# A change to a kernel

A Trainium2 kernel in Tile for eight cores. Each change is traced through the code before it is run; then its result is given, and at the end why.

## The inputs

From the reference program:

~~~python
kernel_name = 'mk_decoder_preln_d1_seqx_r8_6a9439'
~~~

The reference program's inputs, by name, type and shape, before any split over the cores:

~~~text
x: bfloat16 [4, 256, 128]
ctx_1024: bfloat16 [4, 64, 128]
L0_attn_w_qkv: bfloat16 [128, 384]
L0_attn_ln_w: bfloat16 [128]
L0_attn_w_proj: bfloat16 [128, 128]
L0_xattn_ln_gamma: bfloat16 [128]
L0_xattn_ln_beta: bfloat16 [128]
L0_xattn_w_q: bfloat16 [128, 1024]
L0_xattn_w_kv: bfloat16 [128, 2048]
L0_xattn_w_out: bfloat16 [1024, 128]
L0_xattn_b_out: bfloat16 [128]
L0_xattn_gate: bfloat16 [1]
L0_ffn_router_w: bfloat16 [16, 128]
L0_ffn_bias: bfloat16 [16]
L0_ffn_gate_w: bfloat16 [16, 128, 128]
L0_ffn_up_w: bfloat16 [16, 128, 128]
L0_ffn_down_w: bfloat16 [16, 128, 128]
L0_ffn_sh_gate_w: bfloat16 [128, 256]
L0_ffn_sh_up_w: bfloat16 [128, 256]
L0_ffn_sh_down_w: bfloat16 [256, 128]
~~~

## The kernel

This version passes the check below.

~~~python
import ml_dtypes
import numpy as np
import concourse.bass as bass
import concourse.tile as tile
from concourse import mybir
DP = ("core_a", "core_b", "hbm")
F32 = mybir.dt.float32
F32R = mybir.dt.float32r
F16 = mybir.dt.float16
BF = mybir.dt.bfloat16
I32 = mybir.dt.int32
ALU = mybir.AluOpType
ACT = mybir.ActivationFunctionType
AX = mybir.AxisListType
def input_shard_spec():
    return {
        "x": (("core_a", "core_b"), "hbm", None),
        "ctx_1024": (("core_a", "core_b"), None, None),
    }
def _consts():
    p = np.arange(128)
    mask_t = np.where((p[:, None] % 32) > np.arange(32)[None, :], -1e30, 0.0)
    mask_s = np.where(np.arange(32)[None, :] > (p[:, None] % 32), -1e30, 0.0)
    ones_bd = (p[:, None] // 32 == (np.arange(128)[None, :] // 8) % 4).astype(np.float64)
    blk2 = (p[:, None] // 64 == np.arange(2)[None, :]).astype(np.float64)
    c = np.concatenate([mask_t, mask_s, ones_bd, blk2], axis=1)
    return np.ascontiguousarray(c.astype(ml_dtypes.bfloat16))
def kernel(tc: tile.TileContext, ins: dict, outs: list) -> None:
    nc = tc.nc
    sp = nc.sync
    P = 128
    cst = nc.inline_tensor(_consts(), name="kconsts")
    low = nc.inline_tensor(
        np.ascontiguousarray(np.broadcast_to(np.r_[-2.0 - np.arange(16) * 2.0**-19, 3e38], (128, 17)).astype(np.float32)), name="klow"
    )
    with tc.sbuf_pool(name="sb", bufs=1) as sb, tc.psum_pool(name="ps", bufs=1) as ps:
        def st(shape, dt, name):
            return sb.tile(list(shape), dt, name=name)
        def bank(i, shape, dt, name):
            return ps.tile(list(shape), dt, name=name, tag="b%d" % i)
        mine = st([P, 128], BF, "mine")
        every = st([P, 8, 128], BF, "every")
        ET = mybir.EngineType
        with tc.manual_schedule(engines={ET.PE, ET.DVE, ET.Activation, ET.Pool, ET.SP}):
            _body(tc, nc, ins, st, bank, cst, low, mine)
        with tc.collective(replica_groups=[list(range(8))], shared_outs=[every[:]], sems=1) as cc:
            (recv,) = cc.sems
            cc.remote_dma_broadcast_einops(every[:], mine[:], remote_sem=recv, repeat="R (q i) f -> S (R q) i f", sizes={"i": 8})
            cc.wait_inc(recv, 16, acquire=[every[:]])
        sp.dma_start(out=outs[0][:, :, :].flatten_outer_dims().rearrange("(p i) f -> p i f", i=8), in_=every[:])
def _body(tc, nc, ins, st, bank, cst, low, mine):
    P = 128
    pe, act, dve, pool, sp = nc.tensor, nc.scalar, nc.vector, nc.gpsimd, nc.sync
    x_sb = st([P, 128], BF, "x_sb")
    wqkv = st([P, 384], BF, "wqkv")
    ctx = st([64, 128], BF, "ctx")
    cs_t = st([P, 194], BF, "cs_t")
    lnw = st([P, 128], BF, "lnw")
    wkv = st([P, 2048], BF, "wkv")
    wq2 = st([P, 1024], BF, "wq2")
    wp = st([P, 128], BF, "wp")
    wo2 = st([P, 8, 128], BF, "wo2")
    gb = st([P, 2], BF, "gb")
    gate = st([P, 1], BF, "gate")
    bo = st([P, 1], BF, "bo")
    rw = st([16, 128], BF, "rw")
    rbias = st([P, 16], BF, "rbias")
    masked = st([P, 17], F32, "masked")
    gw = st([P, 18, 128], BF, "gw")
    uw = st([P, 18, 128], BF, "uw")
    dw = st([P, 18, 128], BF, "dw")
    sp.dma_start(out=x_sb[:], in_=ins["x"][:, :, :].flatten_outer_dims())
    act.dma_start(out=wqkv[:], in_=ins["L0_attn_w_qkv"][:, :])
    sp.dma_start(out=ctx[:], in_=ins["ctx_1024"][:, :, :].flatten_outer_dims())
    act.dma_start(out=lnw[:], in_=ins["L0_attn_ln_w"][:].unsqueeze(0).broadcast_to([P, 128]))
    sp.dma_start(out=cs_t[:], in_=cst[:, :])
    sp.dma_start(out=wkv[:], in_=ins["L0_xattn_w_kv"][:, :])
    sp.dma_start(out=wq2[:], in_=ins["L0_xattn_w_q"][:, :])
    sp.dma_start(out=wp[:], in_=ins["L0_attn_w_proj"][:, :])
    sp.dma_start(out=wo2[:], in_=ins["L0_xattn_w_out"][:, :].rearrange("(j p) n -> p j n", p=128))
    sp.dma_start(out=gw[:, 16:18, :], in_=ins["L0_ffn_sh_gate_w"][:, :].rearrange("d (s f) -> d s f", s=2))
    sp.dma_start(out=uw[:, 16:18, :], in_=ins["L0_ffn_sh_up_w"][:, :].rearrange("d (s f) -> d s f", s=2))
    sp.dma_start(out=gw[:, 0:16, :], in_=ins["L0_ffn_gate_w"][:, :, :].rearrange("e d f -> d e f"))
    sp.dma_start(out=uw[:, 0:16, :], in_=ins["L0_ffn_up_w"][:, :, :].rearrange("e d f -> d e f"))
    sp.dma_start(out=dw[:, 16:18, :], in_=ins["L0_ffn_sh_down_w"][:, :].rearrange("(s f) d -> f s d", s=2))
    sp.dma_start(out=dw[:, 0:16, :], in_=ins["L0_ffn_down_w"][:, :, :].rearrange("e f d -> f e d"))
    ident_t = st([P, 128], BF, "ident")
    id16_t = st([P, 128], F16, "id16")
    onesf = st([P, 128], BF, "onesf")
    kh = st([P, 4, 136], F16, "kh")
    kl = st([P, 4, 136], F16, "kl")
    vh = st([P, 128], F16, "vh")
    sel = st([P, 4, 4, 32], F16, "sel")
    qh = st([P, 4, 160], F16, "qh")
    ql = st([P, 4, 160], F16, "ql")
    dve.memset(onesf[:], 1.0)
    pool.affine_select(
        out=ident_t[:], in_=onesf[:], pattern=[[-1, 128]], compare_op=ALU.is_equal, fill=0.0, base=0, channel_multiplier=1
    )
    pool.tensor_copy(id16_t[:], ident_t[:])
    ident, id16, ones = ident_t[:], id16_t[:], onesf[:]
    c5 = st([P, 4], F32, "c5")
    dve.memset(c5[:, 1:2], 1e-10)
    dve.memset(c5[:, 2:3], -0.5)
    for t in (kh, qh, kl, ql):
        dve.memset(t[:].rearrange("p a x -> p (a x)").bitcast(F32), 0.0)
    dve.tensor_copy(sel[:], id16_t[:].rearrange("p (g k) -> p g k", k=32).unsqueeze(2).broadcast_to([P, 4, 4, 32]))
    pool.dma_start(out=rw[:], in_=ins["L0_ffn_router_w"][:, :])
    pool.dma_start(out=gate[:], in_=ins["L0_xattn_gate"][:].unsqueeze(0).broadcast_to([P, 1]))
    pool.dma_start(out=gb[:, 0:1], in_=ins["L0_xattn_ln_gamma"][:].unsqueeze(1))
    pool.dma_start(out=gb[:, 1:2], in_=ins["L0_xattn_ln_beta"][:].unsqueeze(1))
    w2 = st([P, 128], F32, "w2")
    pool.tensor_tensor(out=w2[:], in0=lnw[:], in1=lnw[:], op=ALU.mult)
    pool.dma_start(out=rbias[:], in_=ins["L0_ffn_bias"][:].unsqueeze(0).broadcast_to([P, 16]))
    mask_t = cs_t[:, 0:32]
    mask_s = cs_t[:, 32:64]
    ones_bd = cs_t[:, 64:192]
    blk2 = cs_t[:, 192:194]
    act.preload_act_table_set("natural_log_exp_and_others")
    def kview(t):
        return t[:, :, 0:128].rearrange("p a (r e) -> p a r e", e=32)[:, :, :, 0:8]
    def qview(t):
        return t[:, :, 0:32]
    def kflat(t, a):
        return t[:].rearrange("p a x -> p (a x)")[:, a * 128:(a + 1) * 128]
    fill_rhs = ones.unsqueeze(1).broadcast_to([P, 2, 128])
    wcount = [0]
    def warm(n, b, m=128):
        t = bank(b, [P, 256], F32, "warm%d" % wcount[0])
        wcount[0] += 1
        for k in range(n):
            pe.matmul(t[0:m, :], ones[:, 0:m], fill_rhs, start=True, stop=True)
    warm(8, 7)
    xT_ps = bank(0, [P, 128], BF, "xT_ps")
    pe.transpose(xT_ps[:], x_sb[:], ident)
    xT = st([P, 128], BF, "xT")
    dve.tensor_copy(xT[:], xT_ps[:])
    warm(1, 7)
    cs_ps, csb, qkv = {}, {}, {}
    for c, o, cb, qb in (("k", 128, 2, 1), ("q", 0, 4, 5), ("v", 256, 6, 0)):
        cs_t2 = bank(cb, [P, 128], F32, "cs_" + c)
        qkv_t = bank(qb, [P, 128], F32, "qkv_" + c)
        cs_ps[c], qkv[c] = cs_t2, qkv_t
        pe.matmul(cs_t2[:], ones, wqkv[:, o:o + 128], start=True, stop=True)
        pe.matmul(qkv_t[:], xT[:], wqkv[:, o:o + 128], start=True, stop=True)
        csb[c] = st([P, 128], F32, "csb_" + c)
        act.copy(csb[c][:], cs_t2[:])
    cT_ps = bank(2, [P, 64], BF, "cT_ps")
    pe.transpose(cT_ps[:], ctx[:], ident[0:64, 0:64])
    cT = st([P, 64], BF, "cT")
    ST = [bank(3, [P, 256], F32, "STa"), bank(7, [P, 256], F32, "STb")]
    for t in ST:
        pe.matmul(t[:], ident, mask_t.unsqueeze(1).broadcast_to([P, 8, 32]), start=True, stop=False)
    warm(4, 4)
    stt = st([P, 6], F32, "stt")
    mv = st([P, 2], F32, "mv")
    nmu = st([P, 1], F32, "nmu")
    epsp = st([P, 1], F32, "epsp")
    kc = st([P, 128], F32, "kc")
    qc = st([P, 128], F32, "qc")
    vc = st([P, 128], F32, "vc")
    ss = st([P, 2], F32, "ss")
    ssq = st([P, 1], F32, "ssq")
    junk = st([P, 2, 128], F32, "junk")
    dve.bn_stats(stt[:], x_sb[:])
    dve.bn_aggr(mv[:], stt[:])
    dve.tensor_scalar(out=nmu[:], in0=mv[:, 0:1], scalar1=-1.0, scalar2=None, op0=ALU.mult)
    dve.tensor_scalar(out=epsp[:], in0=mv[:, 1:2], scalar1=1e-5, scalar2=1e-6, op0=ALU.add, op1=ALU.mult)
    dve.tensor_scalar(out=ss[:, 1:2], in0=mv[:, 1:2], scalar1=1e-5, scalar2=128.0 * (1.0 - 1e-6), op0=ALU.add, op1=ALU.mult)
    def center(dst, c):
        dve.scalar_tensor_tensor(out=dst[:], in0=csb[c][:], scalar=nmu[:], in1=qkv[c][:], op0=ALU.mult, op1=ALU.add)
    lnk = st([P, 2], F32, "lnk")
    lnq = st([P, 1], F32, "lnq")
    rk = st([P, 2], F32, "rk")
    rq = st([P, 1], F32, "rq")
    center(kc, "k")
    act.activation(out=junk[:, 1, :], in_=kc[:], func=ACT.Square, accum_out=ss[:, 0:1])
    center(qc, "q")
    dve.scalar_tensor_tensor(out=junk[:, 0, :], in0=qc[:], scalar=1.0, in1=qc[:], op0=ALU.mult, op1=ALU.mult, accum_out=ssq[:])
    act.activation(out=lnk[:], in_=ss[:], func=ACT.Ln, bias=epsp[:], scale=1.0 / 128)
    act.activation(out=lnq[:], in_=ssq[:], func=ACT.Ln, bias=epsp[:], scale=1.0 / 128)
    act.activation(out=rk[:], in_=lnk[:], func=ACT.Exp, scale=-0.5)
    act.activation(out=rq[:], in_=lnq[:], func=ACT.Exp, scale=-0.5)
    kw = st([P, 128], F32, "kw")
    center(vc, "v")
    dve.scalar_tensor_tensor(out=kw[:], in0=kc[:], scalar=float(8.0**-0.5), in1=w2[:], op0=ALU.mult, op1=ALU.mult)
    kr = "p (r a d) -> p a r d"
    qr = "p (r e) -> p r e"
    kw_v = kw[:].rearrange(kr, r=4, a=4)
    dve.tensor_scalar(out=kview(kh), in0=kw_v, scalar1=rk[:, 0:1], scalar2=None, op0=ALU.mult)
    act.activation(out=qview(qh), in_=qc[:].rearrange(qr, r=4), func=ACT.Copy, scale=rq[:])
    act.activation(out=vh[:], in_=vc[:], func=ACT.Copy, scale=rk[:, 1:2])
    kn = st([P, 128], F32, "kn")
    qn = st([P, 128], F32, "qn")
    dve.tensor_scalar(out=kn[:], in0=kw[:], scalar1=rk[:, 0:1], scalar2=None, op0=ALU.mult)
    dve.tensor_copy(cT[:], cT_ps[:])
    dve.tensor_tensor(out=kview(kl), in0=kn[:].rearrange(kr, r=4, a=4), in1=kview(kh), op=ALU.subtract)
    pool.tensor_scalar(out=qn[:], in0=qc[:], scalar1=rq[:], scalar2=None, op0=ALU.mult)
    pool.tensor_tensor(out=qview(ql), in0=qn[:].rearrange(qr, r=4), in1=qview(qh), op=ALU.subtract)
    pool.dma_start(out=bo[:], in_=ins["L0_xattn_b_out"][:].unsqueeze(1))
    pool.dma_start(out=masked[:], in_=low[:, :])
    def gv(t):
        return t[:].rearrange("p g (a k) -> p a g k", k=32)
    def pv(t, o):
        return t[:, o:o + 4, :].rearrange("p a (g k) -> p a g k", k=32)
    S = [bank(1, [P, 256], F32, "Sa"), None]
    thk_ps = bank(0, [P, 4, 128], F16, "thk_ps")
    tlk_ps = bank(2, [P, 4, 128], F16, "tlk_ps")
    kTh = st([P, 4, 128], F16, "kTh")
    qTh = st([P, 4, 128], F16, "qTh")
    kTl = st([P, 4, 128], F16, "kTl")
    qTl = st([P, 4, 128], F16, "qTl")
    mask_s8 = mask_s.unsqueeze(1).broadcast_to([P, 8, 32])
    pe.matmul(S[0][:], ident, mask_s8, start=True, stop=False)
    warm(1, 6)
    thq_ps = bank(4, [P, 4, 128], F16, "thq_ps")
    def transpose4(dst, src):
        for a in range(4):
            pe.transpose(dst[:, a, :], kflat(src, a), id16)
    transpose4(thk_ps, kh)
    transpose4(thq_ps, qh)
    transpose4(tlk_ps, kl)
    k2_ps = bank(5, [P, 8, 64], F32, "k2_ps")
    def k2_mm(lo, hi):
        for j in range(lo, hi):
            pe.matmul(k2_ps[:, j, :], wkv[:, 128 * j:128 * j + 128], cT[:], start=True, stop=True)
    k2_mm(0, 4)
    tlq_ps = bank(6, [P, 4, 128], F16, "tlq_ps")
    transpose4(tlq_ps, ql)
    k2_mm(4, 8)
    k2 = st([P, 8, 64], F16, "k2")
    v2 = st([P, 8, 64], F16, "v2")
    tg = st([P, 2], F32, "tg")
    bt = st([P, 1], F16, "bt")
    wsum = st([P, 1], F32, "wsum")
    wpc = st([P, 128], F16, "wpc")
    dve.tensor_copy(gv(kTh), pv(thk_ps, 0))
    dve.tensor_copy(gv(qTh), pv(thq_ps, 0))
    act.activation(out=tg[:, 0:1], in_=gate[:], func=ACT.Exp, scale=2.0)
    act.copy(gv(kTl), pv(tlk_ps, 0))
    dve.tensor_copy(gv(qTl), pv(tlq_ps, 0))
    act.activation(out=k2[:], in_=k2_ps[:], func=ACT.Copy, scale=0.125)
    act.activation(out=junk[:, 0, :], in_=wp[:], func=ACT.Copy, scale=-1.0 / 128, accum_out=wsum[:])
    S[1] = bank(0, [P, 256], F32, "Sb")
    pe.matmul(S[1][:], ident, mask_s8, start=True, stop=False)
    def gcols(g):
        return slice(128 * (g % 2), 128 * (g % 2) + 128)
    for g in range(4):
        pe.matmul(S[g // 2][:, gcols(g)], qTh[:, g, :], kTh[:, g, :], start=False, stop=(g % 2 == 1))
    for kt, qt in ((kTh, qTh), (kTl, qTh), (kTh, qTl)):
        for g in range(4):
            pe.matmul(ST[g // 2][:, gcols(g)], kt[:, g, :], qt[:, g, :], start=False, stop=False)
    nm = [st([P, 8], BF, "nm%d" % i) for i in range(2)]
    PT = [st([P, 2, 128], F16, "PT%d" % i) for i in range(2)]
    for i in range(2):
        dve.tensor_reduce(nm[i][:], S[i][:].rearrange("p (g k) -> p g k", k=32), axis=AX.X, op=ALU.max, negate=True)
        for g in range(2):
            for a in range(4):
                pe.matmul(
                    ST[i][32 * a:32 * a + 32, gcols(g)],
                    nm[i][:, 4 * g + a:4 * g + a + 1].broadcast_to([P, 32]),
                    ident,
                    start=False,
                    stop=(g == 1),
                )
        act.activation(out=PT[i][:].rearrange("p g c -> p (g c)"), in_=ST[i][:], func=ACT.Exp)
    act.activation(out=wpc[:], in_=wp[:], func=ACT.Identity, bias=wsum[:])
    vbh = st([P, 4, 128], F16, "vbh")
    vbh_ps = bank(4, [P, 4, 128], F32, "vbh_ps")
    for g in range(4):
        pe.matmul(vbh_ps[:, g, :], sel[:, g, :, :].rearrange("p a k -> p (a k)"), vh[:], start=True, stop=True)
    wqT_ps = bank(1, [P, 4, 128], BF, "wqT_ps")
    wqT2_ps = bank(6, [P, 4, 128], BF, "wqT2_ps")
    for j in range(4):
        pe.transpose(wqT_ps[:, j, :], wq2[:, 128 * j:128 * j + 128], ident)
    wqT = st([P, 8, 128], BF, "wqT")
    dve.tensor_scalar(out=tg[:, 0:1], in0=tg[:, 0:1], scalar1=1.0, scalar2=None, op0=ALU.add)
    dve.reciprocal(tg[:, 1:2], tg[:, 0:1])
    dve.tensor_scalar(out=tg[:, 0:1], in0=tg[:, 1:2], scalar1=-2.0, scalar2=1.0, op0=ALU.mult, op1=ALU.add)
    dve.tensor_tensor(out=vbh[:], in0=vbh_ps[:], in1=ones_bd.unsqueeze(1).broadcast_to([P, 4, 128]), op=ALU.mult)
    dve.tensor_copy(wqT[:, 0:4, :], wqT_ps[:])
    L_ps = bank(2, [P, 128], F32, "L_ps")
    for i in range(2):
        for r in range(4):
            pe.matmul(
                L_ps[32 * r:32 * r + 32, 64 * i:64 * i + 64],
                ones_bd[:, 32 * r:32 * r + 32],
                PT[i][:, :, 32 * r:32 * r + 32],
                start=True,
                stop=True,
            )
    x1t = bank(5, [P, 128], F32, "x1")
    x1 = x1t[:]
    pe.matmul(x1, ident, x_sb[:], start=True, stop=False, skip_group_check=True)
    rL = st([P, 128], F32, "rL")
    lnL = st([P, 128], F32, "lnL")
    act.activation(out=lnL[:], in_=L_ps[:], func=ACT.Ln)
    act.activation(out=rL[:], in_=lnL[:], func=ACT.Exp, scale=-1.0)
    for j in range(4):
        pe.transpose(wqT2_ps[:, j, :], wq2[:, 512 + 128 * j:640 + 128 * j], ident)
    yT = bank(3, [P, 128], F32, "yT")
    for g in range(4):
        for r in range(4):
            o = yT[32 * r:32 * r + 32, 32 * g:32 * g + 32]
            pe.matmul(o, vbh[:, g, 32 * r:32 * r + 32], PT[g // 2][:, g % 2, 32 * r:32 * r + 32], start=True, stop=True)
    v2_ps = bank(7, [P, 8, 64], F32, "v2_ps")
    idr = st([P, 128], F32R, "idr")
    pool.tensor_copy(idr[:], ident)
    cm = st([P, 128], BF, "cm")
    pool.tensor_scalar(out=cm[:], in0=ident, scalar1=-1.0 / 128, scalar2=None, op0=ALU.add)
    gbf = st([P, 2], F32, "gbf")
    pool.tensor_copy(gbf[:], gb[:])
    beta = st([P, 1], F16, "beta")
    pool.tensor_copy(beta[:], gb[:, 1:2])
    gs = st([P, 8], F32, "gs")
    pool.memset(gs[:, 4:8], -3e38)
    th1 = st([P, 17], F32, "th1")
    pool.memset(th1[:, 16:17], 2e-20)
    yn = st([P, 128], F16, "yn")
    dve.tensor_tensor(out=yn[:], in0=yT[:], in1=rL[:], op=ALU.mult)
    dve.tensor_copy(wqT[:, 4:8, :], wqT2_ps[:])
    G = st([P, 2, 512], F16, "G")
    U = st([P, 2, 4, 128], F16, "U")
    gps = [bank(2, [P, 8, 64], F32, "gp0"), bank(0, [P, 8, 64], F32, "gp1")]
    def g_mm(hf):
        for j in range(4 * hf, 4 * hf + 4):
            for par in range(2):
                pe.matmul(
                    gps[par][:, j, :], wqT[64 * par:64 * par + 64, j, :], k2[64 * par:64 * par + 64, j, :], start=True, stop=True
                )
    g_mm(0)
    for j in range(8):
        pe.matmul(v2_ps[:, j, :], wkv[:, 1024 + 128 * j:1024 + 128 * j + 128], cT[:], start=True, stop=True)
    act.copy(v2[:], v2_ps[:])
    pe.matmul(x1, yn[:], wp[:], start=False, stop=True, skip_group_check=True)
    x1T_t = bank(3, [P, 128], F32, "x1T")
    x1T = x1T_t[:]
    pe.matmul(x1T, cm[:], xT[:], start=True, stop=False, skip_group_check=True)
    pe.matmul(x1T, wpc[:], yn[:], start=False, stop=True, skip_group_check=True)
    xg = st([P, 128], F32, "xg")
    rwT_ps = bank(4, [P, 16], BF, "rwT_ps")
    pe.transpose(rwT_ps[:], rw[:], ident[0:16, 0:16])
    rwT = st([P, 16], BF, "rwT")
    g_mm(1)
    seen = st([P, 8], F32, "seen")
    touched = [0]
    def touch(src):
        i = touched[0]
        touched[0] += 1
        dve.tensor_copy(seen[:, i:i + 1], src)
    def layer_stats(src, tag):
        s6 = st([P, 6], F32, "s6" + tag)
        m2 = st([P, 2], F32, "m2" + tag)
        dve.bn_stats(s6[:], src)
        dve.bn_aggr(m2[:], s6[:])
        return m2
    ups = [bank(6, [P, 4, 128], F32, "up0"), bank(7, [P, 4, 128], F32, "up1")]
    for par in range(2):
        for j in range(8):
            h2 = j % 2
            pe.matmul(
                ups[par][64 * h2:64 * h2 + 64, j // 2, :],
                v2[64 * par:64 * par + 64, j, :],
                wo2[64 * par:64 * par + 64, j, :],
                start=True,
                stop=True,
            )
    mv2 = layer_stats(x1, "b")
    dve.tensor_copy(G[:, 0, :], gps[0][:].rearrange("p j k -> p (j k)"))
    ln2 = st([P, 1], F32, "ln2")
    rstd2 = st([P, 1], F16, "rstd2")
    act.activation(out=ln2[:], in_=mv2[:, 1:2], func=ACT.Ln, bias=c5[:, 1:2], scale=1.0 + 1e-5)
    act.activation(out=rwT[:], in_=rwT_ps[:], func=ACT.Copy, scale=0.5)
    act.activation(out=rstd2[:], in_=ln2[:], func=ACT.Exp, scale=-0.5)
    act.activation(out=xg[:], in_=x1T, func=ACT.Copy, scale=gbf[:, 0:1])
    act.copy(G[:, 1, :], gps[1][:].rearrange("p j k -> p (j k)"))
    rB2 = bank(4, [P, 128], F32, "rB2")
    pe.matmul(rB2[:], rstd2[:].broadcast_to([P, 128]), id16, start=True, stop=True)
    xnT = st([P, 128], F16, "xnT")
    touch(xg[:, 0:1])
    dve.tensor_tensor(out=xnT[:], in0=rB2[:], in1=xg[:], op=ALU.mult)
    xnB = st([P, 128], F16, "xnB")
    act.activation(out=xnB[:], in_=xnT[:], func=ACT.Identity, bias=gbf[:, 1:2])
    act.activation(out=U[:, 0, :, :], in_=ups[0][:], func=ACT.Copy, scale=tg[:, 0:1])
    dve.tensor_scalar(out=U[:, 1, :, :], in0=ups[1][:], scalar1=tg[:, 0:1], scalar2=None, op0=ALU.mult)
    S2 = [bank(1, [P, 512], F32, "S2a"), None]
    STA = bank(2, [P, 4, 128], F32, "STA")
    ST2 = [STA[:, 0:2, :], STA[:, 2:4, :], None, None]
    def st2_mm(q, rhs, first):
        for k in range(2):
            o = 256 * (q % 2) + 128 * k
            pe.matmul(ST2[q][:, k, :], G[:, q // 2, o:o + 128], rhs, start=first and q == 0 and k == 0, stop=False)
    def st2_mm64(q, rhs, first):
        for k in range(2):
            for h2 in range(2):
                o = 256 * (q % 2) + 128 * k + 64 * h2
                pe.matmul(
                    ST2[q][64 * h2:64 * h2 + 64, k, :], G[:, q // 2, o:o + 64], rhs, start=first and k == 0, stop=False
                )
    beta_b = beta[:].broadcast_to([P, 128])
    pe.matmul(S2[0][:], beta_b, G[:, 0, :], start=True, stop=False)
    st2_mm(0, beta_b, True)
    st2_mm(1, beta_b, True)
    pe.matmul(S2[0][:], xnT[:], G[:, 0, :], start=False, stop=True)
    st2_mm(0, xnT[:], False)
    st2_mm(1, xnT[:], False)
    S2[1] = bank(4, [P, 512], F32, "S2b")
    pe.matmul(S2[1][:], xnB[:], G[:, 1, :], start=True, stop=True)
    rs_ps = bank(0, [P, 16], F32, "rs_ps")
    pe.matmul(rs_ps[:], ones, rwT[:], start=True, stop=True)
    nrs = st([P, 16], F32, "nrs")
    act.activation(out=nrs[:], in_=rs_ps[:], func=ACT.Copy, scale=-1.0)
    nm2 = [st([P, 4], BF, "nm2_%d" % q) for q in range(4)]
    PTA = st([P, 4, 128], F16, "PTA")
    PT2 = [PTA[:, 0:2, :], PTA[:, 2:4, :]] + [st([P, 2, 128], F16, "PT2_%d" % q)[:] for q in (2, 3)]
    rlA = st([P, 8], F16, "rlA")
    rl = [rlA[:, 0:4], rlA[:, 4:8]] + [st([P, 4], F16, "rl_%d" % q)[:] for q in (2, 3)]
    PN = [st([P, 2, 128], F16, "PN_%d" % q) for q in range(4)]
    l_ps = [None] * 4
    rlB = [None] * 4
    LB = [0, 1, 4, 2]
    def row_max(q):
        o = 256 * (q % 2)
        dve.tensor_reduce(
            nm2[q][:], S2[q // 2][:, o:o + 256].rearrange("p (h k) -> p h k", k=64), axis=AX.X, op=ALU.max, negate=True
        )
    def sub_max(q):
        for j in range(4):
            h2 = j % 2
            pe.matmul(
                ST2[q][64 * h2:64 * h2 + 64, j // 2, :],
                nm2[q][:, j:j + 1].broadcast_to([P, 64]),
                ident,
                start=False,
                stop=(j >= 2 and q > 0),
            )
    def denominators_mm(q, n):
        l_ps[q] = bank(LB[q], [P, 2 * n], F32, "l_ps%d" % q)
        for k in range(n):
            for th2 in range(2):
                pe.matmul(
                    l_ps[q][64 * th2:64 * th2 + 64, 2 * k:2 * k + 2],
                    (PTA if q == 0 else PT2[q])[:, k, 64 * th2:64 * th2 + 64],
                    blk2,
                    start=True,
                    stop=True,
                )
    def recip(q):
        with nc.allow_low_precision(reason="fp16 softmax denominators"):
            dve.reciprocal(rlA[:] if q == 0 else rl[q], l_ps[q][:])
    def spread(q):
        rlB[q] = bank(LB[q], [P, 2, 128], F16, "rlB%d" % q)
        for j in range(4):
            h2 = j % 2
            pe.transpose(rlB[q][64 * h2:64 * h2 + 64, j // 2, :], rl[q][:, j:j + 1].broadcast_to([P, 64]), id16)
    def norm_p(q):
        dve.tensor_tensor(out=PN[q][:], in0=rlB[q][:], in1=PT2[q], op=ALU.mult)
    row_max(0)
    for q in (2, 3):
        ST2_t = bank(4 + q, [P, 2, 128], F32, "ST2_%d" % q)
        ST2[q] = ST2_t[:]
    sub_max(0)
    st2_mm64(2, xnB[:], True)
    row_max(1)
    sub_max(1)
    st2_mm64(3, xnB[:], True)
    act.activation(out=PTA[:], in_=STA[:], func=ACT.Exp)
    row_max(2)
    row_max(3)
    lgm2 = st([P, 16], F16, "lgm2")
    dve.tensor_scalar(out=lgm2[:], in0=nrs[:], scalar1=mv2[:, 0:1], scalar2=-1.0, op0=ALU.mult, op1=ALU.mult)
    dve.tensor_scalar(out=bt[:], in0=bo[:], scalar1=tg[:, 0:1], scalar2=None, op0=ALU.mult)
    for q in (2, 3):
        sub_max(q)
        act.activation(out=PT2[q], in_=ST2[q], func=ACT.Exp)
    act.preload_act_table_set("silu_and_others")
    denominators_mm(0, 4)
    denominators_mm(2, 2)
    recip(0)
    recip(2)
    for h in range(2):
        o = slice(64 * h, 64 * h + 64)
        pe.matmul(x1t[o, :], bt[:].broadcast_to([P, 64]), id16, start=False, stop=False, skip_group_check=True)
        pe.matmul(x1T_t[o, :], id16_t[:, o], bt[:].broadcast_to([P, 128]), start=False, stop=False, skip_group_check=True)
    warm(1, 6, 64)
    denominators_mm(3, 2)
    recip(3)
    for q in range(4):
        spread(q)
        norm_p(q)
    def u_mm(q):
        for k in range(2):
            for h in range(2):
                pe.matmul(
                    x1t[64 * h:64 * h + 64, :],
                    PN[q][:, k, 64 * h:64 * h + 64],
                    U[:, q // 2, 2 * (q % 2) + k, :],
                    start=False,
                    stop=(q == 3 and k == 1),
                    skip_group_check=True,
                )
    def uT_mm(q):
        for k in range(2):
            for h in range(2):
                pe.matmul(
                    x1T_t[64 * h:64 * h + 64, :],
                    U[:, q // 2, 2 * (q % 2) + k, 64 * h:64 * h + 64],
                    PN[q][:, k, :],
                    start=False,
                    stop=(q == 3 and k == 1),
                    skip_group_check=True,
                )
    u_mm(0)
    uT_mm(0)
    u_mm(1)
    u_mm(2)
    u_mm(3)
    uT_mm(1)
    uT_mm(2)
    uT_mm(3)
    bias2 = st([P, 4, 2, 4], F32, "bias2")
    bias2v = bias2[:].rearrange("p g d e -> p g (d e)")
    for d in range(2):
        pool.tensor_scalar(
            out=bias2[:, :, d, :], in0=rbias[:].rearrange("p (g e) -> p g e", e=4), scalar1=2.0, scalar2=1.0, op0=ALU.mult, op1=ALU.add
        )
    s63 = st([P, 6], F32, "s6c")
    mv3 = st([P, 2], F32, "m2c")
    xh = st([P, 128], BF, "xh")
    xl = st([P, 128], BF, "xl")
    dve.bn_stats(s63[:], x1)
    act.copy(xh[:], x1T)
    dve.bn_aggr(mv3[:], s63[:])
    rstd3 = st([P, 1], F32R, "rstd3")
    v3 = st([P, 1], F32, "v3")
    dve.tensor_scalar(out=v3[:], in0=mv3[:, 1:2], scalar1=1e-5, scalar2=None, op0=ALU.add)
    pool.tensor_tensor(out=rstd3[:], in0=v3[:], in1=c5[:, 2:3], op=ALU.pow)
    lgm3 = st([P, 16], F16, "lgm3")
    dve.tensor_scalar(out=lgm3[:], in0=nrs[:], scalar1=mv3[:, 0:1], scalar2=None, op0=ALU.mult)
    dmur = st([P, 1], F16, "dmur")
    dve.tensor_tensor(out=dmur[:], in0=mv2[:, 0:1], in1=mv3[:, 0:1], op=ALU.subtract)
    dve.tensor_tensor(out=xl[:], in0=x1T, in1=xh[:], op=ALU.subtract)
    warm(3, 7)
    lg = bank(4, [P, 16], F32, "lg")
    pe.matmul(lg[:], id16, lgm2[:], start=True, stop=False)
    pe.matmul(lg[:], xh[:], rwT[:], start=False, stop=False)
    pe.matmul(lg[:], id16, lgm3[:], start=False, stop=False)
    pe.matmul(lg[:], xl[:], rwT[:], start=False, stop=True)
    pe.matmul(x1T, dmur[:].broadcast_to([P, 128]), id16, start=False, stop=True, skip_group_check=True)
    xc = st([P, 128], F32, "xc")
    rB3 = bank(0, [P, 128], F32, "rB3")
    pe.matmul(rB3[:], rstd3[:].broadcast_to([P, 128]), idr[:], start=True, stop=True)
    th = st([P, 16], F32, "th")
    act.activation(out=th[:], in_=lg[:], func=ACT.Tanh, scale=rstd3[:].bitcast(F32))
    dve.tensor_copy(xc[:], x1T)
    warm(3, 7)
    hT = st([P, 128], BF, "hT")
    s2 = st([P, 4, 2, 4], F32, "s2")
    thv = th[:].rearrange("p (g e) -> p g e", e=4)
    dve.tensor_tensor(out=s2[:], in0=thv.unsqueeze(2).broadcast_to([P, 4, 2, 4]), in1=bias2[:], op=ALU.add)
    dve.tensor_tensor(out=hT[:], in0=rB3[:], in1=xc[:], op=ALU.mult)
    grp = [(16, 2), (0, 4), (4, 4), (8, 4), (12, 4)]
    GB = [3, 1, 2, 0, 2]
    UB = [3, 6, 7, 1, 0]
    gp_t, up_t, sg_t, a1_t, us_t, a2_t = [{} for _ in range(6)]
    def gateup(i):
        gate_mm(i)
        up_mm(i)
    def gate_mm(i):
        e0, n = grp[i]
        if i == 0:
            both = bank(3, [P, 4, 128], F32, "gups0")
            gp_t[0], up_t[0] = both[:, 0:2, :], both[:, 2:4, :]
        else:
            gp_t[i] = bank(GB[i], [P, n, 128], F32, "gps%d" % i)
        for k in range(n):
            pe.matmul(gp_t[i][:, k, :], gw[:, e0 + k, :], hT[:], start=True, stop=True)
    def up_mm(i):
        e0, n = grp[i]
        if i > 0:
            up_t[i] = bank(UB[i], [P, n, 128], F32, "ups%d" % i)
        for k in range(n):
            pe.matmul(up_t[i][:, k, :], uw[:, e0 + k, :], hT[:], start=True, stop=True)
    def silu(i):
        sg_t[i] = st([P, grp[i][1], 128], BF, "sg%d" % i)
        act.activation(out=sg_t[i][:], in_=gp_t[i][:], func=ACT.Silu)
    def up_copy(i):
        us_t[i] = st([P, grp[i][1], 128], BF, "us%d" % i)
        act.copy(us_t[i][:], up_t[i][:])
    def a1(i, eng):
        a1_t[i] = st([P, grp[i][1], 128], BF, "a1%d" % i)
        eng.tensor_tensor(out=a1_t[i][:], in0=us_t[i][:] if i in us_t else up_t[i][:], in1=sg_t[i][:], op=ALU.mult)
    s2f = s2[:].rearrange("p g d e -> p g (d e)")
    pr = st([P, 4, 6], F32, "pr")
    dve.tensor_tensor(out=pr[:, :, 0:4], in0=s2f[:, :, 0:4], in1=s2f[:, :, 1:5], op=ALU.add)
    dve.tensor_tensor(out=pr[:, :, 4:6], in0=s2f[:, :, 0:2], in1=s2f[:, :, 2:4], op=ALU.add)
    dve.tensor_scalar(out=th1[:, 0:16], in0=th[:], scalar1=1.0, scalar2=None, op0=ALU.add)
    dve.tensor_reduce(gs[:, 0:4], pr[:], axis=AX.X, op=ALU.max)
    gate_mm(1)
    silu(1)
    gate_mm(2)
    silu(2)
    up_mm(2)
    up_copy(2)
    a1(2, pool)
    up_mm(1)
    gate_mm(3)
    silu(3)
    t8 = st([P, 8], F32, "t8")
    dve.max(t8[:], gs[:])
    gm = st([P, 4], I32, "gm")
    dve.tensor_scalar(out=gm[:], in0=gs[:, 0:4], scalar1=t8[:, 1:2], scalar2=None, op0=ALU.is_ge)
    dve.copy_predicated(
        masked[:, 0:16].rearrange("p (g e) -> p g e", e=4), gm[:].unsqueeze(2).broadcast_to([P, 4, 4]), s2f[:, :, 0:4]
    )
    e8 = st([P, 8], F32, "e8")
    dve.max(e8[:], masked[:, 0:16])
    tw = st([P, 17], BF, "tw")
    tws = st([P, 1], F32, "tws")
    dve.scalar_tensor_tensor(out=tw[:], in0=masked[:], scalar=e8[:, 3:4], in1=th1[:], op0=ALU.is_ge, op1=ALU.mult, accum_out=tws[:])
    cB = [None] * 5
    def spread_cw(g, b):
        cB[g] = bank(b, [P, 4, 128], BF, "cB%d" % g)
        for k in range(4):
            e = 4 * g - 4 + k
            pe.transpose(cB[g][:, k, :], tw[:, e:e + 1].broadcast_to([P, 128]), ident)
    def down(i, src, acc, first, last):
        e0, n = grp[i]
        for k in range(n):
            pe.matmul(acc, src[:, k, :], dw[:, e0 + k, :], start=first and k == 0, stop=last and k == n - 1, skip_group_check=True)
    up_mm(3)
    spread_cw(1, 4)
    a1(1, dve)
    gateup(0)
    silu(0)
    up_copy(0)
    a1(0, pool)
    spread_cw(3, 6)
    gate_mm(4)
    silu(4)
    up_mm(4)
    up_copy(4)
    x2s = st([P, 128], F32, "x2s")
    routed = bank(7, [P, 128], F32, "routed")
    def a2(i, lo=0, hi=4):
        if lo == 0:
            a2_t[i] = st([P, 4, 128], BF, "a2%d" % i)
        dve.tensor_tensor(out=a2_t[i][:, lo:hi, :], in0=cB[i][:, lo:hi, :], in1=a1_t[i][:, lo:hi, :], op=ALU.mult)
    rt1 = st([P, 1], F32, "rt1")
    rtw = st([P, 1], F32, "rtw")
    touch(cB[1][:, 3, 0:1])
    a2(1)
    spread_cw(2, 4)
    dve.reciprocal(rt1[:], tws[:])
    a1(3, dve)
    touch(cB[3][:, 3, 0:1])
    a2(3)
    down(1, a2_t[1], routed[:], True, False)
    spread_cw(4, 1)
    down(0, a1_t[0], x1, False, True)
    act.activation(out=rtw[:], in_=rt1[:], func=ACT.Copy, scale=2.5)
    act.copy(x2s[:], x1)
    down(3, a2_t[3], routed[:], False, False)
    a2(2)
    down(2, a2_t[2], routed[:], False, False)
    a1(4, dve)
    touch(cB[4][:, 3, 0:1])
    a2(4, 0, 3)
    a2(4, 3, 4)
    touch(x2s[:, 0:1])
    down(4, a2_t[4], routed[:], False, True)
    dve.scalar_tensor_tensor(out=mine[:], in0=routed[:], scalar=rtw[:], in1=x2s[:], op0=ALU.mult, op1=ALU.add)
~~~

## The check

Each version is built for the chip and then run in the instruction-level simulator with its race detector on. The run must end, and the outputs must be finite and agree with the reference within bounds. A version can fail by a data race, a semaphore race, a deadlock, NaN or inf, wrong values, a read of memory that it has not written, or a refusal by the build. The simulator fills memory that was never written with NaN and refuses most reads of bytes that still belong to an earlier tile. Tile gives a tile its slot at its first write; tiles of one tag take their slots in the order in which the code first writes them, while other ready work may be reordered; a deadlock over slots is found when the kernel is built.

## Change 1, to the kernel above

~~~diff
--- before.py
+++ after.py
@@ -384,12 +384,22 @@
     act.activation(out=U[:, 0, :, :], in_=ups[0][:], func=ACT.Copy, scale=tg[:, 0:1])
     dve.tensor_scalar(out=U[:, 1, :, :], in0=ups[1][:], scalar1=tg[:, 0:1], scalar2=None, op0=ALU.mult)
     S2 = [bank(1, [P, 512], F32, "S2a"), None]
-    STA = bank(2, [P, 4, 128], F32, "STA")
-    ST2 = [STA[:, 0:2, :], STA[:, 2:4, :], None, None]
+    pool.tensor_scalar(out=bt[:], in0=bo[:], scalar1=tg[:, 0:1], scalar2=None, op0=ALU.mult)
+    bias2 = st([P, 4, 2, 4], F32, "bias2")
+    bias2v = bias2[:].rearrange("p g d e -> p g (d e)")
+    for d in range(2):
+        pool.tensor_scalar(
+            out=bias2[:, :, d, :], in0=rbias[:].rearrange("p (g e) -> p g e", e=4), scalar1=2.0, scalar2=1.0, op0=ALU.mult, op1=ALU.add
+        )
+    ST2 = [None] * 4
+    def st2_bank(q, b):
+        t = bank(b, [P, 2, 128], F32, "ST2_%d" % q)
+        ST2[q] = t[:]
+    st2_bank(0, 2)
     def st2_mm(q, rhs, first):
         for k in range(2):
             o = 256 * (q % 2) + 128 * k
-            pe.matmul(ST2[q][:, k, :], G[:, q // 2, o:o + 128], rhs, start=first and q == 0 and k == 0, stop=False)
+            pe.matmul(ST2[q][:, k, :], G[:, q // 2, o:o + 128], rhs, start=first and k == 0, stop=False)
     def st2_mm64(q, rhs, first):
         for k in range(2):
             for h2 in range(2):
@@ -400,25 +410,23 @@
     beta_b = beta[:].broadcast_to([P, 128])
     pe.matmul(S2[0][:], beta_b, G[:, 0, :], start=True, stop=False)
     st2_mm(0, beta_b, True)
-    st2_mm(1, beta_b, True)
     pe.matmul(S2[0][:], xnT[:], G[:, 0, :], start=False, stop=True)
     st2_mm(0, xnT[:], False)
-    st2_mm(1, xnT[:], False)
     S2[1] = bank(4, [P, 512], F32, "S2b")
     pe.matmul(S2[1][:], xnB[:], G[:, 1, :], start=True, stop=True)
+    st2_bank(1, 0)
+    st2_mm(1, xnB[:], True)
     rs_ps = bank(0, [P, 16], F32, "rs_ps")
     pe.matmul(rs_ps[:], ones, rwT[:], start=True, stop=True)
     nrs = st([P, 16], F32, "nrs")
     act.activation(out=nrs[:], in_=rs_ps[:], func=ACT.Copy, scale=-1.0)
     nm2 = [st([P, 4], BF, "nm2_%d" % q) for q in range(4)]
-    PTA = st([P, 4, 128], F16, "PTA")
-    PT2 = [PTA[:, 0:2, :], PTA[:, 2:4, :]] + [st([P, 2, 128], F16, "PT2_%d" % q)[:] for q in (2, 3)]
-    rlA = st([P, 8], F16, "rlA")
-    rl = [rlA[:, 0:4], rlA[:, 4:8]] + [st([P, 4], F16, "rl_%d" % q)[:] for q in (2, 3)]
+    PT2 = [st([P, 2, 128], F16, "PT2_%d" % q)[:] for q in range(4)]
+    rl = [st([P, 4], F16, "rl_%d" % q)[:] for q in range(4)]
     PN = [st([P, 2, 128], F16, "PN_%d" % q) for q in range(4)]
     l_ps = [None] * 4
     rlB = [None] * 4
-    LB = [0, 1, 4, 2]
+    LB = [1, 2, 4, 0]
     def row_max(q):
         o = 256 * (q % 2)
         dve.tensor_reduce(
@@ -432,22 +440,22 @@
                 nm2[q][:, j:j + 1].broadcast_to([P, 64]),
                 ident,
                 start=False,
-                stop=(j >= 2 and q > 0),
+                stop=(j >= 2),
             )
-    def denominators_mm(q, n):
-        l_ps[q] = bank(LB[q], [P, 2 * n], F32, "l_ps%d" % q)
-        for k in range(n):
+    def denominators_mm(q):
+        l_ps[q] = bank(LB[q], [P, 4], F32, "l_ps%d" % q)
+        for k in range(2):
             for th2 in range(2):
                 pe.matmul(
                     l_ps[q][64 * th2:64 * th2 + 64, 2 * k:2 * k + 2],
-                    (PTA if q == 0 else PT2[q])[:, k, 64 * th2:64 * th2 + 64],
+                    PT2[q][:, k, 64 * th2:64 * th2 + 64],
                     blk2,
                     start=True,
                     stop=True,
                 )
     def recip(q):
         with nc.allow_low_precision(reason="fp16 softmax denominators"):
-            dve.reciprocal(rlA[:] if q == 0 else rl[q], l_ps[q][:])
+            dve.reciprocal(rl[q], l_ps[q][:])
     def spread(q):
         rlB[q] = bank(LB[q], [P, 2, 128], F16, "rlB%d" % q)
         for j in range(4):
@@ -456,38 +464,41 @@
     def norm_p(q):
         dve.tensor_tensor(out=PN[q][:], in0=rlB[q][:], in1=PT2[q], op=ALU.mult)
     row_max(0)
-    for q in (2, 3):
-        ST2_t = bank(4 + q, [P, 2, 128], F32, "ST2_%d" % q)
-        ST2[q] = ST2_t[:]
+    def exp_p(q):
+        act.activation(out=PT2[q], in_=ST2[q], func=ACT.Exp)
+    st2_bank(2, 6)
+    st2_bank(3, 7)
+    row_max(0)
     sub_max(0)
+    exp_p(0)
     st2_mm64(2, xnB[:], True)
     row_max(1)
     sub_max(1)
+    exp_p(1)
     st2_mm64(3, xnB[:], True)
-    act.activation(out=PTA[:], in_=STA[:], func=ACT.Exp)
     row_max(2)
     row_max(3)
     lgm2 = st([P, 16], F16, "lgm2")
     dve.tensor_scalar(out=lgm2[:], in0=nrs[:], scalar1=mv2[:, 0:1], scalar2=-1.0, op0=ALU.mult, op1=ALU.mult)
-    dve.tensor_scalar(out=bt[:], in0=bo[:], scalar1=tg[:, 0:1], scalar2=None, op0=ALU.mult)
-    for q in (2, 3):
-        sub_max(q)
-        act.activation(out=PT2[q], in_=ST2[q], func=ACT.Exp)
+    sub_max(2)
+    exp_p(2)
+    denominators_mm(0)
+    sub_max(3)
+    exp_p(3)
     act.preload_act_table_set("silu_and_others")
-    denominators_mm(0, 4)
-    denominators_mm(2, 2)
+    denominators_mm(1)
     recip(0)
+    recip(1)
+    spread(0)
+    norm_p(0)
+    denominators_mm(2)
     recip(2)
-    for h in range(2):
-        o = slice(64 * h, 64 * h + 64)
-        pe.matmul(x1t[o, :], bt[:].broadcast_to([P, 64]), id16, start=False, stop=False, skip_group_check=True)
-        pe.matmul(x1T_t[o, :], id16_t[:, o], bt[:].broadcast_to([P, 128]), start=False, stop=False, skip_group_check=True)
-    warm(1, 6, 64)
-    denominators_mm(3, 2)
+    spread(1)
+    denominators_mm(3)
     recip(3)
-    for q in range(4):
-        spread(q)
-        norm_p(q)
+    norm_p(1)
+    spread(2)
+    norm_p(2)
     def u_mm(q):
         for k in range(2):
             for h in range(2):
@@ -511,19 +522,16 @@
                     skip_group_check=True,
                 )
     u_mm(0)
+    for h in range(2):
+        o = slice(64 * h, 64 * h + 64)
+        pe.matmul(x1t[o, :], bt[:].broadcast_to([P, 64]), id16, start=False, stop=False, skip_group_check=True)
+        pe.matmul(x1T_t[o, :], id16_t[:, o], bt[:].broadcast_to([P, 128]), start=False, stop=False, skip_group_check=True)
     uT_mm(0)
-    u_mm(1)
-    u_mm(2)
-    u_mm(3)
-    uT_mm(1)
-    uT_mm(2)
-    uT_mm(3)
-    bias2 = st([P, 4, 2, 4], F32, "bias2")
-    bias2v = bias2[:].rearrange("p g d e -> p g (d e)")
-    for d in range(2):
-        pool.tensor_scalar(
-            out=bias2[:, :, d, :], in0=rbias[:].rearrange("p (g e) -> p g e", e=4), scalar1=2.0, scalar2=1.0, op0=ALU.mult, op1=ALU.add
-        )
+    spread(3)
+    norm_p(3)
+    for q in range(1, 4):
+        u_mm(q)
+        uT_mm(q)
     s63 = st([P, 6], F32, "s6c")
     mv3 = st([P, 2], F32, "m2c")
     xh = st([P, 128], BF, "xh")
~~~

### Trace

1. The diff, hunk by hunk.
 - Hunk 1: `bt` and `bias2` move to Pool, earlier. The shared `STA` (bank 2) is replaced by per-quarter tiles from `st2_bank(q, b)`, with q0 in tag b2. `st2_mm` now has `start=first and k == 0`.
 - Hunk 2: q1 drops its beta/xnT pair. `st2_bank(1, 0)` puts ST2_1 in tag b0, written by `st2_mm(1, xnB[:], True)`, just before `rs_ps = bank(0, ...)`. `PTA` and `rlA`, which held q0 and q1, are each split in two, so that there are four `PT2` and four `rl` tiles. `LB` becomes [1, 2, 4, 0].
 - Hunk 3: `sub_max` has `stop=(j >= 2)`; `denominators_mm(q)` always writes [P, 4]; `recip` writes `rl[q]`.
 - Hunk 4: a second `row_max(0)`, a new `exp_p`, ST2_2/ST2_3 through `st2_bank` in b6/b7, and a new order of denominators, reciprocals, spreads and norms. `warm(1, 6, 64)` goes.
 - Hunk 5: the `bt` matmuls come after `u_mm(0)`; `spread(3)` and `norm_p(3)` are late; u/uT are interleaved.

2. Pool's early `bt`: are its operands written and legal? `bo` is loaded by `pool.dma_start(out=bo[:], ...)` well above. The last write of `tg[:, 0:1]` is the DVE `scalar1=-2.0, scalar2=1.0` line, also above. `bt` was created with `k2`. All are SBUF, so the Trainium skill's PSUM page, which bars GpSimd from PSUM, is respected. `rbias` was DMAed earlier, and `bias2` is first read in the later `s2` add. These moves hold.

3. Accumulation in ST2_0 and ST2_1. For q=0: k=0 has start=True and clears the bits of the whole 2 KiB bank, then writes columns 0..127. k=1 has start=False on columns 128..255, whose bits are clear, so it overwrites. The xnT pass then adds. That matches the PSUM page's rule that a matmul without the first flag overwrites where the bit is clear. For q=1 the single pass uses xnB = xnT + beta, which gives the same sum as the beta and xnT passes, up to fp16 rounding; q=2 and q=3 already used that form. Values are sound here.

4. Tag b0, in order of first writes around the change: gp1, ST2_1, rs_ps, l_ps3, rlB3, rB3. The pool has `bufs=1`, so b0 is one slot and every tile must leave before the next is first written.
 - gp1 leaves after `act.copy(G[:, 1, :], gps[1]...)`, which is above. ST2_1 can then take the slot at `pe.matmul(ST2[q][:, k, :], ...)`.
 - The next PE line is `pe.matmul(rs_ps[:], ones, rwT[:], start=True, stop=True)`, the first write of rs_ps.
 - Question: has ST2_1 finished by then? Its remaining accessors are `sub_max(1)`, which is four PE matmuls into `ST2[1]`, and `exp_p(1)`, the ACT read of `ST2[1]`. Both stand after the rs_ps matmul in code.

5. Can PE go past the rs_ps matmul to run `sub_max(1)`? The body runs under `tc.manual_schedule(engines={ET.PE, ET.DVE, ET.Activation, ET.Pool, ET.SP})`, which names PE, so its instructions stand in the written order. The tensor-engine page says matmuls start and complete in program order; only weight loads are pulled ahead. PE therefore stops at the rs_ps matmul.
 - rs_ps waits for ST2_1 to be released.
 - That release waits for `exp_p(1)` on ACT, which waits for `sub_max(1)` on PE.
 - `sub_max(1)` stands behind the rs_ps matmul on PE.
 The cycle closes on PE itself. ACT is held too: `act.activation(out=nrs[:], in_=rs_ps[:], ...)` precedes `exp_p(0)` and `exp_p(1)` on ACT and needs rs_ps.

6. Could rs_ps simply take the slot while ST2_1 is live? A tile is released only after all its accessors, and the tag has one slot, so no second address exists. In the old text rs_ps followed gp1, whose only reader was already above it; q1 lived in `STA` on bank 2. That is why the same rs_ps line was harmless before.

7. Remaining tags.
 - b1: S2a's last reader is `row_max(1)`, ahead of `denominators_mm(0)`; rlB0 follows `recip(0)`.
 - b2: ST2_0 is last read by `exp_p(0)`; l_ps1 comes later, and rlB1 follows `recip(1)`.
 - b4: S2b ends at `row_max(3)`, l_ps2 at `recip(2)`, rlB2 at `norm_p(2)`, before `lg`.
 - b6 and b7: ups0 and ups1 are read into `U` before ST2_2 and ST2_3.
 - In b0 beyond the cycle, l_ps3 ends at `recip(3)` and rlB3 at `norm_p(3)`, before rB3.
 None of these adds a cycle.

8. The duplicate `row_max(0)` writes the same `nm2[0]` from the same complete `S2[0]` before `sub_max(0)`; it costs time only. All four `rl[q]` and `PT2[q]` have a writer ahead of their readers. The removed `warm` tile had no reader. The `bt` matmuls only add into x1t and x1T_t with start=False, so moving them after `u_mm(0)` keeps the sums.

9. Weighing: arithmetic, operands and the other banks hold. The one fault is in b0, where rs_ps is first written between ST2_1's first write and its later accessors on the same in-order engine. It depends on no timing, and a cycle over slots is found at build. The forecast is a deadlock.

Verdict before the run: it deadlocks (chance of passing: 5 in 100).

### Result

The version deadlocked.

~~~text
concourse.bass_interp.DeadlockException: Deadlock detected!
Tile rs_ps_509 (needed by I-510, InstMatmult from kernel.py::420) is waiting for a slot of tag 'b0' of pool 'ps' (bufs=1); all of that tag's slots are held by ST2_1_506.
If the tiles on a line above must be live at the same time, raise bufs= for their tag or give some of them another tag.
Core 0, ins I-512, InstActivation from kernel.py::422 deadlocked waiting for instruction I-510, InstMatmult from kernel.py::420 to complete in instruction I-512
Core 0, ins I-533, InstMatmult from kernel.py::438 deadlocked waiting for instruction I-510, InstMatmult from kernel.py::420 to start in instruction I-533
Core 0, ins I-534, InstMatmult from kernel.py::438 deadlocked waiting for instruction I-533, InstMatmult from kernel.py::438 to start in instruction I-534
Core 0, ins I-535, InstMatmult from kernel.py::438 deadlocked waiting for instruction I-534, InstMatmult from kernel.py::438 to start in instruction I-535
Core 0, ins I-537, InstActivation from kernel.py::468 deadlocked waiting for instruction I-536, InstMatmult from kernel.py::438 to complete in instruction I-537
Core 0, ins I-537, InstActivation from kernel.py::468 deadlocked waiting for instruction I-533, InstMatmult from concourse/ker
~~~

## Trying a fix

Steps 4 and 5 found this fault: rs_ps_509, needed by I-510, waits for tag b0, held by ST2_1_506; I-533 of sub_max stands behind I-510. The repair must end one tile's use before the other's first write. Putting rs_ps first keeps ST2_1 in b0.

~~~diff
--- before.py
+++ after.py
@@ -415,10 +415,10 @@
     S2[1] = bank(4, [P, 512], F32, "S2b")
     pe.matmul(S2[1][:], xnB[:], G[:, 1, :], start=True, stop=True)
-    st2_bank(1, 0)
-    st2_mm(1, xnB[:], True)
     rs_ps = bank(0, [P, 16], F32, "rs_ps")
     pe.matmul(rs_ps[:], ones, rwT[:], start=True, stop=True)
     nrs = st([P, 16], F32, "nrs")
     act.activation(out=nrs[:], in_=rs_ps[:], func=ACT.Copy, scale=-1.0)
+    st2_bank(1, 0)
+    st2_mm(1, xnB[:], True)
     nm2 = [st([P, 4], BF, "nm2_%d" % q) for q in range(4)]
     PT2 = [st([P, 2, 128], F16, "PT2_%d" % q)[:] for q in range(4)]
~~~

Tag b0 now runs gp1, rs_ps, ST2_1, l_ps3, rlB3, rB3. The only reader of rs_ps is the nrs copy, which needs nothing later on PE, so ST2_1 gets its slot; its last reader, exp_p(1), precedes l_ps3. PE gains a wait on ACT there, but no cycle. The tile count is unchanged. What remains is a fault hidden by the deadlock, such as rounding in the single xnB pass or another slot order; recounting the other tags shows none. Chance of passing: 90 in 100.

The patched version passed the check.

The run confirms that the new order in b0 builds and that the values agree; it was not run on a chip. The patch cures the fault. The first `ST2_1` matmul now waits for the `nrs` copy. "The repair must end one tile's use before the other's first write" holds only while both share b0; `rs_ps` could go in b6, between `ups0` and `ST2_2`.

## Why change 1 failed

A tag with `bufs=1` is one slot, so each tile's last access must be able to run before the next tile's first write; an access on the same engine as that first write, where `tc.manual_schedule` names the engine, must stand earlier in the code, and an access on another engine must not depend on work behind that write. Both facts come from the code. In the passing kernel `rs_ps` followed `gp1`, whose last reader `act.copy(G[:, 1, :], ...)` stood above it, and quarter 1 lived in `STA` on b2.

On a chip. The build stops while the instructions are being ordered, so no program exists and nothing reaches a chip.

The trace in hindsight. Steps 4 to 6 decided it: b0's order of first writes, then PE's program order, reached the pair the message names. One slip, away from the fault: step 1 says that `bt` and `bias2` move to Pool, yet the deleted lines show `bias2` already on `pool.tensor_scalar`, so it only moves earlier. The failing run supports step 5's answer that PE cannot pass the `rs_ps` matmul. The clean forecasts of step 7 for the other tags are supported by the patched version, which leaves those tags as they were.

To carry over. When a change gives a new tile a tag with `bufs=1`, list that tag's first writes in code order and check, for the new tile and for the one before it, that every accessor on the in-order engine of the next tile's first write stands before that write, and that no accessor on another engine waits for work behind it.
